# A change to a kernel

A Trainium2 kernel in raw Bass. Each change is traced through the code before it is run; then its result is given, and at the end why.

## The inputs

From the reference program:

~~~python
kernel_name = 'mk_conv_seq_d2_conv_nchw128_r4_8f1e76'
~~~

The reference program's inputs, by name, type and shape:

~~~text
x: float32 [8, 32, 32, 32]
L0_conv_ln1_g: float32 [32]
L0_conv_ln1_b: float32 [32]
L0_conv_scale: float32 [1]
L0_conv_q1: float32 [32, 32, 1, 1]
L0_conv_q3: float32 [32, 32, 3, 3]
L0_conv_k1: float32 [32, 32, 1, 1]
L0_conv_k3: float32 [32, 32, 3, 3]
L0_conv_v1: float32 [32, 32, 1, 1]
L0_conv_v3: float32 [32, 32, 3, 3]
L0_conv_o_w: float32 [32, 32, 1, 1]
L0_conv_ln2_g: float32 [32]
L0_conv_ln2_b: float32 [32]
L0_conv_g1: float32 [64, 32, 1, 1]
L0_conv_g3: float32 [64, 64, 3, 3]
L0_conv_i1: float32 [64, 32, 1, 1]
L0_conv_i3: float32 [64, 64, 3, 3]
L0_conv_r1: float32 [32, 64, 1, 1]
L1_conv_conv1_w: float32 [32, 32, 3, 3]
L1_conv_conv1_b: float32 [32]
L1_conv_conv2_w: float32 [32, 32, 3, 3]
L1_conv_conv2_b: float32 [32]
L1_conv_mask_w: float32 [32, 32, 3, 3]
L1_conv_mask_b: float32 [32]
L1_conv_q_w: float32 [32, 32, 1, 1]
L1_conv_q_b: float32 [32]
L1_conv_k_w: float32 [32, 32, 1, 1]
L1_conv_k_b: float32 [32]
L1_conv_v_w: float32 [32, 32, 1, 1]
L1_conv_v_b: float32 [32]
~~~

## The kernel

This version passes the check below. Parts that the changes do not touch are left out, as marked.

~~~python
from contextlib import ExitStack
import concourse.bass as bass
from concourse import mybir
F32 = mybir.dt.float32
BF16 = mybir.dt.bfloat16
ALU = mybir.AluOpType
ACT = mybir.ActivationFunctionType
AX = mybir.AxisListType
P = 128
B, C, H, W = 8, 32, 32, 32
PAIRS = B // 2
R = P // C
RH = H // R
BLK = RH * W
PW = W + 2
PLANE = (H + 2) * W
D = 4
EC = 64
# ... lines 19 to 23 left out
KEYS = KH * KW
TA, TB = RH // TH, W // TW
UNITS = 2 * TA * TB
UPB = UNITS // 2
KSLOT = 64
GI_BANKS = (1, 3, 2, 0)
K_EQ, K_HEAD, K_SELJ, K_AVG, K_ID, K_WIN = 0, 32, 160, 164, 292, 420
K_END = K_WIN + UPB * KEYS
V_BC1, V_BC2, V_BM, V_BQ, V_BK, V_BV, V_SCALE, V_LN, V_OW = 0, 1, 2, 3, 4, 5, 6, 7, 7 + 4 * W
V_END = V_OW + D * C
WD = W // D
SLOTS = D + 3
I_MEAN, I_SHIFT, I_MOMENT, I_WAIT, I_BLOCK_VAR, I_VAR, I_RSTD = range(7)
class Signal:
    def __init__(self, sem, per_pair, start):
        counts = [per_pair] * PAIRS if isinstance(per_pair, int) else per_pair
        self.sem, self.counts, self.start = sem, counts, start
# ... lines 41 to 43 left out
    def before(self, pair):
        return self.at(pair, 0)
    def done(self, pair):
        return self.at(pair, self.counts[pair])
def build(nc, x, shape_consts, vectors, w1_qkv, w3_qkv, w1_gi, w3_gi, conv_w, l1_qkv, r1_t, out):
    with ExitStack() as ctx:
        def sb(name, shape, dt=F32):
            return ctx.enter_context(nc.sbuf_tensor(name, shape, dt))
# ... lines 52 to 54 left out
        def signal(name, per_pair, start=0):
            signals.append(Signal(sem(name), per_pair, start))
            return signals[-1]
        ps = ctx.enter_context(nc.psum_tensor("ps", [P, 8, BANK], F32))
# ... lines 59 to 68 left out
        w_bd = sb("w_bd", [P, 3, P])
        w_r1 = sb("w_r1", [P, 2, C])
        ident_bf = sb("ident_bf", [P, P], BF16)
        win_bf = sb("win_bf", [P, UPB * KEYS], BF16)
        inv_scale = sb("inv_scale", [P, 1])
        half_bm = sb("half_bm", [P, 1])
        ones = sb("ones", [P, 2 * BLK])
        neg_half = sb("neg_half", [P, 2 * RH])
        x_norm = sb("x_norm", [P, 2, BLK])
        x_res = sb("x_res", [P, 2, BLK])
        x1 = sb("x1", [P, 2, BLK])
        x2 = sb("x2", [P, 2, BLK])
        out_s = sb("out_s", [P, 2, BLK])
        ln1_out = sb("ln1_out", [P, SLOTS, 2, RH * WD])
        ln2_out = sb("ln2_out", [P, 2, BLK])
# ... lines 84 to 90 stand in the diff
        ln_c, ln_d, ln_q = [[sb(f"{t}_{n}", [P, 2 * RH, W]) for n in (1, 2)] for t in ("ln_c", "ln_d", "ln_q")]
        ln_s = [sb(f"ln_s_{n}", [P, 4, 2 * RH]) for n in (1, 2)]
        qk_t = sb("qk_t", [P, 2, BANK])
        v4 = sb("v4", [P, 2, BLK])
        sc_m = sb("sc_m", [P, 2 * D, C])
        sc_d = sb("sc_d", [P, 2 * D])
        sm = sb("sm", [P, 4, 2 * D])
        mix_p = sb("mix_p", [P, 2, D, C])
        mix_s = sb("mix_s", [P, 2, C])
        mix = sb("mix", [P, 2, R, C])
        gate = sb("gate", [P, 4, BANK])
        gi = sb("gi", [P, 2, BANK])
        hn = sb("hn", [P, 2, BLK])
        hc = sb("hc", [P, 2, BLK])
        st6 = sb("st6", [P, 2, 6])
# ... lines 106 to 109 left out
        omm = sb("omm", [P, 2 * BLK])
        xm = sb("xm", [P, 2, RH + 2, PW])
        q_bd = sb("q_bd", [P, UNITS, R, TH * TW])
        k_h = sb("k_h", [P, 2, RH + 2, PW])
        xw = sb("xw", [P, UNITS, KEYS])
        v_t = sb("v_t", [P, UNITS // 2, P])
        prob = sb("prob", [P, UNITS, KSLOT])
        wsm = sb("wsm", [P, 3, UNITS])
        p_t = sb("p_t", [P, UNITS // 2 * R, 2, TH * TW])
        out1 = sb("out1", [P, 2 * BLK])
        res = sb("res", [P, 2 * BLK])
        pv = sb("pv", [P, 2 * BLK])
        dif = sb("dif", [P, 2 * BLK])
        table_in = sb("table_in", [P, 1])
        s_consts, s_vec = sem("shape_consts_loaded"), sem("vectors_loaded")
# ... lines 125 to 136 stand in the diff
        g_qkt_sb = signal("qkt_in_sbuf", 2)
        g_v4 = signal("v4_in_psum", 1, start=1)
        g_v4_sb = signal("v4_in_sbuf", 1)
        g_gram = signal("gram_in_psum", 1, start=1)
        g_score = signal("score_steps", 11)
        g_rep = signal("scores_by_head", 1)
        g_pexp = signal("head_exp", 1)
        g_y = signal("attn_out_in_psum", 1, start=1)
        g_x1 = signal("x1_done", 1)
        g_i = signal("gate_info_in_psum", 4, start=1)
        g_gelu = signal("gelu_done", 4)
        g_gi = signal("gated", 4, start=1)
        g_r1 = signal("r1_in_psum", 1, start=1)
        g_x2 = signal("x2_done", 1, start=1)
        g_xw = signal("key_windows", 2 * TA)
# ... lines 152 to 188 left out
        def average_bank(early):
            return 2 if early else 5
        def mask_bank(early):
            return 3 if early else 6
        def conv2_bank(early):
            return 1 if early else 7
        def flat(t):
            return t.rearrange("p i m -> p (i m)")
        def plane(t):
            return t[:, :, :].rearrange("p i (y x) -> p i y x", x=W)
        def shift_copies(copy, src, planes, s, row_blocks):
            cut_left, cut_right = max(1 - s, 0), max(s - 1, 0)
            n = W - cut_left - cut_right
            for r in row_blocks:
                ins = copy(plane(planes)[C * s:C * s + C, :, 1 + RH * r:1 + RH * r + RH, cut_left:cut_left + n],
# ... lines 204 to 219 stand in the diff
            def load(dst, loaded, pair):
                sp.dma_start(flat(dst[:, :, :]).unsqueeze(1), x_dram[:, bass.ts(pair, 1), :])\
                  .then_inc(loaded.sem, 16)
            load(x_norm, g_xn, 0)
            sp.dma_start(vec[:, :], vectors).then_inc(s_vec, 16)
            sp.dma_start(w1b[:, :], w1_gi).then_inc(s_w, 16)
            sp.dma_start(w3b[:, :, :, :], w3_gi).then_inc(s_w, 16)
            sp.wait_ge(s_zero_bd, 3)
            sp.dma_start(w_conv[0:3 * C, :, :, :], conv_w).then_inc(s_diag, 16)
            for r in range(R):
                sp.dma_start(w_bd[C * r:C * r + C, :, C * r:C * r + C], l1_qkv).then_inc(s_diag, 16)
            for h in range(2):
                sp.dma_start(w_r1[EC * h:EC * h + EC, h, :], r1_t).then_inc(s_diag, 16)
            for g in signals:
# ... lines 234 to 243 stand in the diff
                sp.dma_start(xm[0:P - C, :, RH + 1, :], xm[C:P, :, 1, :]).then_inc(g_halo.sem, 16)
            def store(pair):
                sp.wait_ge(g_fin.sem, g_fin.done(pair))
                sp.dma_start(out_dram[:, bass.ts(pair, 1), :], flat(out_s[:, :, :]).unsqueeze(1))\
                  .then_inc(g_out.sem, 16)
            def load_norm(pair):
                sp.wait_ge(g_ln[0].sem, g_ln[0].at(pair - 1, 2))
                load(x_norm, g_xn, pair)
            def load_res(pair):
                if not is_first(pair):
                    sp.wait_ge(g_x1.sem, g_x1.done(pair - 1))
                load(x_res, g_x, pair)
            def step(pair, norm):
                if norm:
                    load_norm(pair + 3)
                load_res(pair + 2)
                halo(pair)
                if norm:
                    ln1_planes(pair + 3)
                store(pair)
            load_norm(1)
            sp.wait_ge(s_zero, Z_LN1)
            ln1_planes(0)
            load_res(0)
            ln1_planes(1)
            load_norm(2)
            load_res(1)
            ln1_planes(2)
            step(0, True)
            step(PAIRS - 3, False)
            but_last, last = PAIRS - 2, PAIRS - 1
# ... lines 275 to 278 left out
            sp.wait_ge(g_out.sem, g_out.done(last))
        @block.gpsimd
        def _(pool):
            nc.gpsimd.memset(neg_half[:, :], -0.5).then_inc(s_zero, 1)
            nc.gpsimd.memset(ones[:, :], 1.0).then_inc(s_zero, 1)
            def clear(t, done=s_zero):
                nc.gpsimd.memset(t[:], 0.0).then_inc(done, 1)
            def rstd(n, pair):
                g, rs = g_ln[n], g_rs[n]
# ... lines 288 to 294 left out
            def scaled_weights(pair):
                pool.wait_ge(g_inr.sem, g_inr.done(pair))
                pool.wait_ge(g_c2.sem, g_c2.before(pair))
# ... lines 298 to 302 left out
            def residual(pair):
                g = g_res
                pool.wait_ge(g_xm.sem, g_xm.at(pair, 1))
                pool.wait_ge(g_fin.sem, g_fin.before(pair))
# ... lines 307 to 312 left out
                pool.wait_ge(g.sem, g.at(pair, 3))
                nc.gpsimd.tensor_tensor(res[:, :], res[:, :], dif[:, :], ALU.subtract).then_inc(g.sem, 1)
            def final(pair):
                g = g_fin
                pool.wait_ge(g_pv_sb.sem, g_pv_sb.done(pair))
                nc.gpsimd.tensor_tensor(dif[:, :], pv[:, :], omm[:, :], ALU.mult).then_inc(g.sem, 1)
                pool.wait_ge(g.sem, g.at(pair, 1))
                pool.wait_ge(g_out.sem, g_out.before(pair))
                nc.gpsimd.tensor_tensor(flat(out_s[:, :, :]), dif[:, :], res[:, :], ALU.add).then_inc(g.sem, 1)
            def step(pair, norm):
                residual(pair)
                if norm:
                    rstd(0, pair + 3)
                rstd(1, pair + 2)
# ... lines 327 to 338 stand in the diff
            clear(prob, s_late)
            clear(p_t, s_late)
            rstd(1, 0)
            rstd(0, 2)
            pool.wait_ge(s_diag, 16 * (1 + R + 2))
            rstd(1, 1)
            inorm_rstd(0)
            scaled_weights(0)
            step(0, True)
            step(PAIRS - 3, False)
            but_last, last = PAIRS - 2, PAIRS - 1
            residual(but_last)
            inorm_rstd(last)
            scaled_weights(last)
            final(but_last)
            residual(last)
        @block.scalar
        def _(act):
            act.dma_start(w1a[:, :], w1_qkv).then_inc(s_w, 16)
            act.dma_start(w3a[:, :, :, :], w3_qkv).then_inc(s_w, 16)
            act.dma_start(kc[:, :], shape_consts).then_inc(s_consts, 16)
            def squares(n, pair):
                g, sq = g_ln[n], g_sq[n]
                act.wait_ge(g.sem, g.at(pair, 2))
                nc.scalar.activation(ln_q[n][:, :, :], ln_c[n][:, :, :], ACT.Square).then_inc(sq.sem, 1)
            def act_copy(o, i):
# ... lines 365 to 375 stand in the diff
                act.wait_ge(g_qkt.sem, g_qkt.at(pair, i + 1))
                act.wait_ge(g_gram.sem, g_gram.before(pair))
                nc.scalar.activation(qk_t[:, i, :], ps[:, i, :], ACT.Copy).then_inc(g_qkt_sb.sem, 1)
            def v4_evac(pair):
                act.wait_ge(g_v4.sem, g_v4.done(pair))
                act.wait_ge(g_y.sem, g_y.before(pair))
                nc.scalar.activation(v4[:, :, :].rearrange("p i m -> p (i m)"), ps[:, 2, :], ACT.Copy)\
                  .then_inc(g_v4_sb.sem, 1)
            def load_exp_table():
                nc.scalar.activation(table_in[:, :], vec[:, V_SCALE:V_SCALE + 1], ACT.Exp)
            def head_exp(pair):
                act.wait_ge(g_score.sem, g_score.at(pair, 5))
                nc.scalar.activation(sm[:, 2, :], sm[:, 1, :], ACT.Exp).then_inc(g_pexp.sem, 1)
            def gelu(pair, n):
                act.wait_ge(g_i.sem, g_i.at(pair, n + 1))
                act.wait_ge(g_gi.sem, g_gi.before(pair))
                nc.scalar.activation(gate[EC:P, n, :], ps[0:EC, GI_BANKS[n], :], ACT.Gelu).then_inc(g_gelu.sem, 1)
            def conv1_evac(pair, early=False):
                act.wait_ge(g_in.sem, g_in.at(pair, 1))
                act.wait_ge(g_act.sem, g_act.before(pair))
                nc.scalar.activation(hc[:, :, :].rearrange("p i m -> p (i m)"), ps[:, conv1_bank(early), :],
                                     ACT.Identity, bias=vec[:, V_BC1:V_BC1 + 1]).then_inc(g_c1_sb.sem, 1)
            def tanh_mask(pair, early=False):
                act.wait_ge(g_mk.sem, g_mk.done(pair))
                act.wait_ge(g_xm.sem, g_xm.before(pair))
                act.wait_ge(g_res.sem, g_res.before(pair))
                nc.scalar.activation(th[:, :], ps[:, mask_bank(early), :], ACT.Tanh, bias=half_bm[:, 0:1], scale=0.5)\
                  .then_inc(g_th.sem, 1)
            def out1_evac(pair, early=False):
                act.wait_ge(g_c2.sem, g_c2.done(pair))
                act.wait_ge(g_res.sem, g_res.before(pair))
# ... lines 407 to 409 left out
            def q_evac(pair):
                act.wait_ge(g_q.sem, g_q.done(pair))
                act.wait_ge(g_s.sem, g_s.before(pair))
                for r in range(R // 2):
# ... lines 414 to 417 left out
            def k_evac(pair):
                act.wait_ge(g_k.sem, g_k.done(pair))
                for i in range(2):
                    nc.scalar.activation(k_h[:, i, :, :].rearrange("p y x -> p (y x)"),
                                         ps[:, 5 + i, 0:(RH + 2) * PW], ACT.Identity,
                                         bias=vec[:, V_BK:V_BK + 1]).then_inc(g_k_sb.sem, 1)
            def key_windows(pair):
                act.wait_ge(g_halo.sem, g_halo.done(pair))
                act.wait_ge(g_v.sem, g_v.before(pair))
                for ia in range(2 * TA):
                    i, a = ia // TA, ia % TA
                    for b in range(TB):
                        ins = nc.scalar.activation(
                            xw[:, TB * ia + b, :].rearrange("p (y x) -> p y x", x=KW),
                            xm[:, i, TH * a:TH * a + KH, TW * b:TW * b + KW], ACT.Copy)
                    ins.then_inc(g_xw.sem, 1)
# ... lines 434 to 438 left out
            def probs_t(pair):
                act.wait_ge(g_pv.sem, g_pv.before(pair))
                for t in range(2):
                    act.wait_ge(g_t.sem, g_t.at(pair, t + 1))
                    for h in range(2):
                        rows = slice(KSLOT * h, KSLOT * h + KSLOT)
                        nc.scalar.activation(p_t[rows, 4 * R * t:4 * R * t + 4 * R, h, :],
                                             ps[rows, (7, 4)[t], :].rearrange("p (q m) -> p q m", m=TH * TW),
                                             ACT.Copy).then_inc(g_t_sb.sem, 1)
            def pv_evac(pair):
                act.wait_ge(g_pv.sem, g_pv.done(pair))
                act.wait_ge(g_fin.sem, g_fin.before(pair))
                nc.scalar.activation(pv[:, :], ps[:, 5, :], ACT.Identity, bias=vec[:, V_BV:V_BV + 1])\
                  .then_inc(g_pv_sb.sem, 1)
            def ln1_planes(pair):
                planes("ln1", ln1_out, sh_ln1, g_ln[0], g_v4, pair)
            def ln2_planes(pair):
                planes("ln2", ln2_out, sh_ln2, g_ln[1], g_i, pair)
            def x2_planes(pair):
                planes("x2", x2, sh_x2, g_x2, g_c1, pair)
            def in_planes(pair):
                planes("in", act_c, sh_in, g_lr, g_c2, pair)
            def step(pair, norm):
# ... lines 462 to 467 left out
                v4_evac(pair + 2)
# ... lines 469 to 478 left out
                gelu(pair + 1, 0)
                gelu(pair + 1, 1)
                if norm:
                    ln1_planes(pair + 3)
                gelu(pair + 1, 2)
                gelu(pair + 1, 3)
                probs_t(pair)
                x2_planes(pair + 1)
                pv_evac(pair)
            act.wait_ge(s_vec, 16)
            load_exp_table()
            squares(0, 0)
            act.wait_ge(s_zero, Z_LN1)
            ln1_planes(0)
# ... lines 493 to 501 stand in the diff
            act.wait_ge(s_zero, Z_PADS)
            ln2_planes(0)
            v4_evac(1)
            head_exp(1)
            squares(0, 2)
            gelu(0, 0)
            gelu(0, 1)
            gelu(0, 2)
            gelu(0, 3)
# ... lines 511 to 517 stand in the diff
            load_exp_table()
            squares(1, last)
            conv1_evac(but_last)
            in_planes(but_last)
            ln2_planes(last)
            tanh_mask(but_last)
            out1_evac(but_last)
            gelu(last, 0)
            gelu(last, 1)
            q_evac(but_last)
            k_evac(but_last)
            gelu(last, 2)
            gelu(last, 3)
            key_windows(but_last)
            x2_planes(last)
            window_exp(but_last)
            conv1_evac(last, True)
            in_planes(last)
            tanh_mask(last, True)
            probs_t(but_last)
            pv_evac(but_last)
            q_evac(last)
            k_evac(last)
            key_windows(last)
            window_exp(last)
            out1_evac(last, True)
            probs_t(last)
        @block.vector
        def _(dve):
# ... lines 547 to 552 stand in the diff
                qk_f = ps[:, 0, 0:12 * C].rearrange("p (d m y o) -> p d m y o", d=2, m=2, o=C)
                for d in range(2):
                    nc.vector.tensor_copy(w_qk[:, :, d, :, :].rearrange("p y m o -> p m y o"), qk_f[:, d])\
                      .then_inc(s_wready, 1)
                nc.vector.tensor_copy(w_v[:, :, :], ps[:, 2, 0:3 * C].rearrange("p (y o) -> p y o", o=C))\
                  .then_inc(s_wready, 1)
            def other_constants():
                dve.wait_ge(s_fold, 2)
                gi_f = ps[0:3 * C, 1, 0:6 * EC].rearrange("p (m y o) -> p m y o", m=2, o=EC)
                nc.vector.tensor_copy(w_gi[:, :, :, :].rearrange("p y m o -> p m y o"), gi_f).then_inc(s_wready, 1)
                nc.vector.reciprocal(inv_scale[:, :], vec[:, V_SCALE:V_SCALE + 1]).then_inc(s_wready, 1)
                nc.vector.tensor_scalar(half_bm[:, :], vec[:, V_BM:V_BM + 1], 0.5, None, ALU.mult)\
                  .then_inc(s_wready, 1)
                dve.wait_ge(s_consts, 16)
                nc.vector.tensor_copy(ident_bf[:, :], kc[:, K_ID:K_ID + P]).then_inc(s_wready, 1)
                nc.vector.tensor_copy(win_bf[:, :], kc[:, K_WIN:K_END]).then_inc(s_wready, 1)
                dve.wait_ge(s_wready, W_ALL)
            def clear(*buffers):
                for t in buffers:
                    nc.vector.memset(t[:], 0.0).then_inc(s_late, 1)
            def ln_per_row(n, k):
                return ln_s[n][:, k, :].unsqueeze(2).broadcast_to([P, 2 * RH, W])
            def ln_per_col(k):
                return vec[:, V_LN + W * k:V_LN + W * k + W].unsqueeze(1).broadcast_to([P, 2 * RH, W])
            def ln_center(n, src, pair):
                g = g_ln[n]
                x3 = src.rearrange("p i (y x) -> p (i y) x", x=W)
                nc.vector.reduce_sum(ln_s[n][:, 0, :], x3, AX.X).then_inc(g.sem, 1)
                dve.wait_ge(g.sem, g.at(pair, 1))
                nc.vector.scalar_tensor_tensor(out=ln_c[n][:, :, :], in0=ln_per_row(n, 0), scalar=1.0 / W, in1=x3,
# ... lines 583 to 586 left out
            def ln_var(n, pair):
                g, sq = g_ln[n], g_sq[n]
# ... lines 589 to 591 left out
                nc.vector.tensor_scalar(ln_s[n][:, 2, :], ln_s[n][:, 1, :], 1.0 / W, EPS, ALU.mult, ALU.add)\
                  .then_inc(g.sem, 1)
            def ln_apply(n, dst, name, pair):
                g, rs = g_ln[n], g_rs[n]
                dve.wait_ge(rs.sem, rs.done(pair))
                nc.vector.tensor_tensor(ln_d[n][:, :, :], ln_d[n][:, :, :], ln_per_row(n, 3), ALU.mult)\
                  .then_inc(g.sem, 1)
                dve.wait_ge(g.sem, g.at(pair, 6))
                planes_read(name, pair)
                by_col, centered = ln_per_col(2 * n + 1), ln_d[n][:, :, :]
                if n == 0:
                    to = dst[:, 1:1 + D, :, :].rearrange("p d i (y x) -> p d (i y) x", x=WD)
                    by_col, centered = [t.rearrange("p y (x d) -> p d y x", d=D) for t in (by_col, centered)]
                else:
                    to = dst[:, :, :].rearrange("p i (y x) -> p (i y) x", x=W)
                nc.vector.tensor_tensor(to, by_col, centered, ALU.subtract).then_inc(g.sem, 1)
            def ln1_neighbours(pair):
                g = g_ln[0]
                dve.wait_ge(g.sem, g.at(pair, 7))
                rows = ln1_out[:, :, :, :].rearrange("p d i (y x) -> p d (i y) x", x=WD)
                nc.vector.tensor_copy(rows[:, 0, :, 1:WD], rows[:, D, :, 0:WD - 1]).then_inc(g.sem, 1)
                nc.vector.tensor_copy(rows[:, D + 1:SLOTS, :, 0:WD - 1], rows[:, 1:SLOTS - D, :, 1:WD])\
                  .then_inc(g.sem, 1)
            def planes_read(name, pair):
                for engine, g in planes_by[name].items():
                    if engine != "dve":
# ... lines 618 to 628 stand in the diff
                dve.wait_ge(g_xn.sem, g_xn.done(pair))
                ln_center(0, x_norm[:, :, :], pair)
            def ln1_apply(pair):
                ln_apply(0, ln1_out, "ln1", pair)
                ln1_neighbours(pair)
                planes("ln1", ln1_out, sh_ln1, g_ln[0], g_v4, pair)
            sm3 = [sm[:, k, :].rearrange("p (i e) -> p i e", e=D) for k in range(3)]
            def per_image(col):
                return sm[:, 3, col:col + 2].unsqueeze(2).broadcast_to([P, 2, D])
            def head_scores(pair):
                g = g_score
                dve.wait_ge(g_gram.sem, g_gram.done(pair))
                eq = kc[:, K_EQ:K_EQ + C].unsqueeze(1).broadcast_to([P, 2 * D, C])
                nc.vector.tensor_tensor(sc_m[:, :, :], ps[:, 3, 0:2 * P].rearrange("p (e c) -> p e c", c=C),
                                        eq, ALU.mult).then_inc(g.sem, 1)
                dve.wait_ge(g.sem, g.at(pair, 1))
                nc.vector.reduce_sum(sc_d[:, :], sc_m[:, :, :], AX.X).then_inc(g.sem, 1)
            def head_max(pair):
                g = g_score
                dve.wait_ge(g_rep.sem, g_rep.done(pair))
                nc.vector.tensor_scalar(sm[:, 0, :], ps[:, 3, 2 * P:2 * P + 2 * D], inv_scale[:, 0:1], None,
# ... lines 650 to 654 left out
            def head_mix(pair):
# ... lines 656 to 663 left out
                for i in range(2):
                    p_b = sm[:, 0, D * i:D * i + D].unsqueeze(2).broadcast_to([P, D, C])
                    ow = vec[:, V_OW:V_OW + D * C].rearrange("p (e o) -> p e o", o=C)
# ... lines 667 to 672 left out
                sel = kc[:, K_SELJ:K_SELJ + R].unsqueeze(2).broadcast_to([P, R, C])
                for i in range(2):
                    mul = nc.vector.tensor_tensor(mix[:, i, :, :], sel,
                                                  mix_s[:, i, :].unsqueeze(1).broadcast_to([P, R, C]), ALU.mult)
# ... lines 677 to 684 left out
            def ln2_apply(pair):
                ln_apply(1, ln2_out, "ln2", pair)
                planes("ln2", ln2_out, sh_ln2, g_ln[1], g_i, pair)
            def gated(pair, n):
                dve.wait_ge(g_gelu.sem, g_gelu.at(pair, n + 1))
                dve.wait_ge(g_r1.sem, g_r1.before(pair))
                nc.vector.tensor_tensor(gi[EC * (n % 2):EC * (n % 2) + EC, n // 2, :], ps[EC:P, GI_BANKS[n], :],
                                        gate[EC:P, n, :], ALU.mult).then_inc(g_gi.sem, 1)
            def x2_sum(pair):
                dve.wait_ge(g_r1.sem, g_r1.done(pair))
                dve.wait_ge(g_res.sem, g_res.before(pair))
# ... lines 696 to 698 left out
            def inorm(pair, early=False):
                g = g_in
                dve.wait_ge(g_c1.sem, g_c1.done(pair))
                dve.wait_ge(g_avg.sem, g_avg.before(pair))
                for i in range(2):
                    ins = nc.vector.bn_stats(st6[:, i, :], ps[:, conv1_bank(early), BLK * i:BLK * i + BLK])
                ins.then_inc(g.sem, 1)
                dve.wait_ge(g.sem, g.at(pair, 1))
                nc.vector.memset(inorm_v[:, I_WAIT, :], 0.0)
                for i in range(2):
                    ins = nc.vector.bn_aggr(st[:, i, :], st6[:, i, :])
                ins.then_inc(g.sem, 1)
# ... lines 711 to 713 left out
            def inorm_mean(pair, early=False):
# ... lines 715 to 723 left out
                for i in range(2):
                    shift = inorm_v[:, I_SHIFT, i:i + 1]
                    ins = nc.vector.scalar_tensor_tensor(
                        out=inorm_v[:, I_MOMENT, i:i + 1], in0=shift, scalar=shift,
                        in1=inorm_v[:, I_BLOCK_VAR, i:i + 1], op0=ALU.mult, op1=ALU.add)
                ins.then_inc(g.sem, 1)
            def center(pair):
                dve.wait_ge(g_c1_sb.sem, g_c1_sb.done(pair))
                dve.wait_ge(g_in.sem, g_in.at(pair, 5))
                dve.wait_ge(g_lr.sem, g_lr.before(pair))
                for i in range(2):
                    ins = nc.vector.tensor_scalar(hn[:, i, :], hc[:, i, :], inorm_v[:, I_MEAN, i:i + 1], None,
                                                  ALU.subtract)
                ins.then_inc(g_act.sem, 1)
# ... lines 738 to 740 left out
            def lrelu(pair):
                dve.wait_ge(g_c2.sem, g_c2.before(pair))
# ... lines 743 to 747 left out
            def in_planes(pair):
                planes("in", act_c, sh_in, g_lr, g_c2, pair)
            def scaled_act(pair):
                dve.wait_ge(g_inr.sem, g_inr.done(pair))
                dve.wait_ge(g_lr.sem, g_lr.done(pair))
                dve.wait_ge(g_xm.sem, g_xm.before(pair))
                for i in range(2):
                    ins = nc.vector.tensor_scalar(act_in[:, i, :], act_c[:, i, :], inorm_v[:, I_RSTD, i:i + 1], None,
                                                  ALU.mult)
                ins.then_inc(g_sc.sem, 1)
            def masked(pair):
# ... lines 759 to 762 left out
                dve.wait_ge(g_v.sem, g_v.before(pair))
                nc.vector.tensor_tensor(xm[:, :, 1:1 + RH, 1:1 + W],
                                        msk[:, :].rearrange("p (i y x) -> p i y x", i=2, x=W),
                                        act_in[:, :, :].rearrange("p i (y x) -> p i y x", x=W), ALU.mult)\
                  .then_inc(g_xm.sem, 1)
            def q_evac(pair):
                dve.wait_ge(g_q.sem, g_q.done(pair))
                dve.wait_ge(g_s.sem, g_s.before(pair))
                for r in range(R // 2, R):
# ... lines 772 to 775 left out
            def v_evac(pair):
                dve.wait_ge(g_v.sem, g_v.done(pair))
                dve.wait_ge(g_pv.sem, g_pv.before(pair))
# ... lines 779 to 781 left out
            def window_softmax(pair):
                g = g_sm
                dve.wait_ge(g_t.sem, g_t.before(pair))
# ... lines 785 to 804 left out
            def final(pair):
                g = g_fin
                dve.wait_ge(g_fin.sem, g_fin.before(pair))
# ... lines 808 to 812 left out
                dve.wait_ge(g_out.sem, g_out.before(pair))
                nc.vector.tensor_tensor(flat(out_s[:, :, :]), dif[:, :], res[:, :], ALU.add).then_inc(g.sem, 1)
            def x2_all(pair):
                x2_sum(pair)
                planes("x2", x2, sh_x2, g_x2, g_c1, pair)
            def step(pair, norm):
# ... lines 819 to 839 left out
                window_probs(pair)
                if norm:
                    ln1_apply(pair + 3)
                gated(pair + 1, 0)
                gated(pair + 1, 1)
                gated(pair + 1, 2)
                gated(pair + 1, 3)
                x2_all(pair + 1)
            ln1_center(0)
            ln_var(0, 0)
            dve.wait_ge(s_zero_bd, 6)
            folded_qkv()
            dve.wait_ge(s_zero, Z_LN1)
            ln1_apply(0)
# ... lines 854 to 866 stand in the diff
            ln2_apply(0)
            head_scores(1)
            head_max(1)
# ... lines 870 to 876 stand in the diff
            gated(0, 3)
            x2_all(0)
            ln1_apply(2)
            step(0, True)
            step(PAIRS - 3, False)
            but_last, last = PAIRS - 2, PAIRS - 1
            ln2_center(last)
            ln_var(1, last)
            inorm(but_last)
            inorm_mean(but_last)
            center(but_last)
            variance(but_last)
            lrelu(but_last)
            in_planes(but_last)
# ... lines 891 to 916 left out
        def _(pe):
# ... lines 918 to 925 left out
            for s in range(3):
                mm = nc.tensor.matmul(ps[C * s:C * s + C, 2, 0:3 * C], w1a[:, 2 * C:3 * C], w3a[:, s, 2, :],
                                      start=True, stop=True)
            mm.then_inc(s_fold, 1)
            for m in range(2):
                for s in range(3):
                    mm = nc.tensor.matmul(ps[C * s:C * s + C, 1, 3 * EC * m:3 * EC * m + 3 * EC],
                                          w1b[:, C * m:C * m + C], w3b[:, s, m, :], start=True, stop=True)
            mm.then_inc(s_fold, 1)
            def block_conv(planes, bank, weight):
                for dy in range(3):
                    for r in range(R):
                        mm = nc.tensor.matmul(ps[C * r:C * r + C, bank, :], weight(dy),
                                              plane(planes)[:, :, RH * r + dy:RH * r + dy + RH, 0:W],
                                              start=(dy == 0), stop=(dy == 2))
                return mm
            def planes_ready(name, pair):
                for g in planes_by[name].values():
                    pe.wait_ge(g.sem, g.done(pair))
            def qk(pair, i, halves=(0, 1)):
                planes_ready("ln1", pair)
                if i == 1 and not is_first(pair):
                    pe.wait_ge(g_x2.sem, g_x2.before(pair - 1))
                for h in halves:
                    for d in range(0, D, 2):
                        to = ps[:, i, 2 * P * h:2 * P * h + 2 * P]\
# ... lines 952 to 958 stand in the diff
                    mm.then_inc(g_qkt.sem, 1)
            def v_by_head(pair):
# ... lines 961 to 967 stand in the diff
                if not is_first(pair):
                    pe.wait_ge(g_x1.sem, g_x1.done(pair - 1))
                for i in range(2):
                    pe.wait_ge(g_qkt_sb.sem, g_qkt_sb.at(pair, i + 1))
                    t = qk_t[:, i, :].rearrange("p (h m k) -> p h m k", h=2, m=2)
                    for h in range(2):
                        mm = nc.tensor.matmul(ps[:, 3, P * i:P * i + P], t[:, h, 1, :], t[:, h, 0, :],
                                              start=(h == 0), stop=(h == 1))
                mm.then_inc(g_gram.sem, 1)
            def by_head(pair):
                pe.wait_ge(g_score.sem, g_score.at(pair, 2))
                nc.tensor.matmul(ps[:, 3, 2 * P:2 * P + 2 * D], kc[:, K_HEAD:K_HEAD + P], sc_d[:, :],
                                 start=True, stop=True).then_inc(g_rep.sem, 1)
            def attn_out(pair):
                pe.wait_ge(g_score.sem, g_score.done(pair))
                pe.wait_ge(g_v4_sb.sem, g_v4_sb.done(pair))
                for i in range(2):
                    mm = nc.tensor.matmul(ps[:, 3, BLK * i:BLK * i + BLK],
                                          mix[:, i, :, :].rearrange("p j o -> p (j o)"), v4[:, i, :],
                                          start=True, stop=True)
                mm.then_inc(g_y.sem, 1)
# ... lines 989 to 992 left out
            def gate_info(pair, i):
                xs = plane(sh_ln2)
                planes_ready("ln2", pair)
                pe.wait_ge(g_x1.sem, g_x1.done(pair))
                for h in range(2):
                    for dy in range(3):
                        y = H // 2 * h + dy
                        mm = nc.tensor.matmul(ps[:, GI_BANKS[2 * i + h], :],
                                              w_gi[:, dy, :, :].rearrange("p m o -> p (m o)"),
                                              xs[:, i, y:y + H // 2, 0:W], start=(dy == 0), stop=(dy == 2))
                    mm.then_inc(g_i.sem, 1)
            def reduce_1(pair):
                pe.wait_ge(g_gi.sem, g_gi.done(pair))
                for r in range(R):
                    mm = nc.tensor.matmul(ps[C * r:C * r + C, 1, :], w_r1[:, r // 2, :],
                                          gi[:, :, BLK * (r % 2):BLK * (r % 2) + BLK], start=True, stop=True)
                mm.then_inc(g_r1.sem, 1)
            def conv1(pair, early=False):
                planes_ready("x2", pair)
                if not early:
                    pe.wait_ge(g_t_sb.sem, g_t_sb.before(pair))
                block_conv(sh_x2, conv1_bank(early), lambda dy: w_conv[:, 0, dy, :]).then_inc(g_c1.sem, 1)
            def average_mean(pair, early=False):
                avg = kc[:, K_AVG:K_AVG + P]
                pe.wait_ge(g_in.sem, g_in.at(pair, 2))
                if not early:
                    pe.wait_ge(g_pv_sb.sem, g_pv_sb.before(pair))
# ... lines 1020 to 1025 left out
            def refine_conv(k, bank):
                for i in range(2):
                    for dy in range(3):
                        for r in range(R):
                            mm = nc.tensor.matmul(ps[C * r:C * r + C, bank, BLK * i:BLK * i + BLK],
                                                  w_in[:, i, k, dy, :],
                                                  plane(sh_in)[:, i, RH * r + dy:RH * r + dy + RH, 0:W],
                                                  start=(dy == 0), stop=(dy == 2))
                return mm
# ... lines 1035 to 1040 left out
            def window_q(pair):
                pe.wait_ge(g_xm.sem, g_xm.done(pair))
                for ia in range(2 * TA):
                    i, a = ia // TA, ia % TA
                    rhs = xm[:, i, 1 + TH * a:1 + TH * a + TH, 1:1 + W]\
                        .rearrange("p y (b x) -> p b y x", x=TW)
                    mm = nc.tensor.matmul(ps[:, 4, P * ia:P * ia + P], w_bd[:, 0, :], rhs, start=True, stop=True)
                mm.then_inc(g_q.sem, 1)
            def window_k(pair):
                pe.wait_ge(g_pv_sb.sem, g_pv_sb.before(pair))
# ... lines 1051 to 1053 left out
                for i in range(2):
                    mm = nc.tensor.matmul(ps[:, 5 + i, 0:(RH + 2) * PW], w_bd[:, 1, :],
                                          xm[:, i, :, :].rearrange("p y x -> p (y x)"), start=True, stop=True)
                mm.then_inc(g_k.sem, 1)
            def window_v(pair, early=False):
# ... lines 1059 to 1062 left out
                for u in range(UNITS):
                    half, t = u % 2, u // 2
                    mm = nc.tensor.matmul(ps[KSLOT * half:KSLOT * half + KEYS, (7, 4)[t // 4],
                                             P * (t % 4):P * (t % 4) + P],
                                          xw[:, u, :], w_bd[:, 2, :], start=True, stop=True)
                mm.then_inc(g_v.sem, 1)
            def window_scores(pair):
                pe.wait_ge(g_q_sb.sem, g_q_sb.done(pair))
                pe.wait_ge(g_k_sb.sem, g_k_sb.done(pair))
                for bank in range(2):
                    nc.tensor.matmul(ps[:, 5 + bank, 0:UPB * KEYS], ident_bf[:, :], win_bf[:, :],
                                     start=True, stop=False, skip_group_check=True)
                    for n in range(UPB):
                        u = UPB * bank + n
                        i, a, b = u // (TA * TB), u // TB % TA, u % TB
                        for r in range(0, R, 2):
                            mm = nc.tensor.matmul(ps[C * r:C * r + 2 * C, 5 + bank, KEYS * n:KEYS * n + KEYS],
# ... lines 1080 to 1082 left out
                    mm.then_inc(g_s.sem, 1)
            def probs_transposed(pair):
                for t in range(UNITS // 2):
# ... lines 1086 to 1088 left out
                    mm = nc.tensor.transpose(ps[:, (7, 4)[t // 4], P * (t % 4):P * (t % 4) + P],
                                             prob[:, 2 * t:2 * t + 2, :].rearrange("p u k -> p (u k)"),
                                             kc[:, K_ID:K_ID + P])
                    if t % 4 == 3:
                        mm.then_inc(g_t.sem, 1)
            def window_out(pair):
                pe.wait_ge(g_t_sb.sem, g_t_sb.done(pair))
                for t in range(UNITS // 2):
                    i, a, b = t // (TA * TB // 2), t // (TB // 2) % TA, 2 * (t % (TB // 2))
                    for r in range(R):
                        o = ps[C * r:C * r + C, 5, :].rearrange("p (i a y b x) -> p i a b y x", i=2, a=TA, b=TB, x=TW)
                        mm = nc.tensor.matmul(o[:, i, a, b:b + 2, :, :], v_t[:, t, C * r:C * r + C],
                                              p_t[:, R * t + r, :, :].rearrange("p h m -> p (h m)"),
                                              start=True, stop=True)
                mm.then_inc(g_pv.sem, 1)
            def step(pair, norm):
                attn_out(pair + 1)
                conv1(pair)
                qk(pair + 2, 0)
                average_mean(pair)
                qk(pair + 2, 1, (0,))
                average_var(pair)
                qk(pair + 2, 1, (1,))
                gram(pair + 2)
                v_by_head(pair + 2)
                mask_conv(pair)
                by_head(pair + 2)
                conv2(pair)
                front_read(pair + 2)
                window_q(pair)
                window_k(pair)
                window_scores(pair)
                window_v(pair)
                gate_info(pair + 1, 0)
                gate_info(pair + 1, 1)
                probs_transposed(pair)
                reduce_1(pair + 1)
                window_out(pair)
            pe.wait_ge(s_wready, W_QKV)
            qk(0, 0)
            pe.wait_ge(s_fold, 2)
# ... lines 1130 to 1140 stand in the diff
            by_head(1)
            front_read(1)
            pe.wait_ge(s_wready, W_ALL)
            pe.wait_ge(s_diag, 16 * (1 + R + 2))
# ... lines 1145 to 1151 stand in the diff
            attn_out(last)
            conv1(but_last)
            average_mean(but_last)
            average_var(but_last)
            mask_conv(but_last)
            conv2(but_last)
            gate_info(last, 0)
            window_q(but_last)
            window_k(but_last)
            gate_info(last, 1)
            reduce_1(last)
            window_scores(but_last)
            conv1(last, True)
            window_v(but_last)
            average_mean(last, True)
# ... lines 1167 to 1177 left out
def shape_constants():
# ... lines 1179 to 1182 left out
    c[:, K_HEAD:K_HEAD + P] = (p[:, None] // C == p // C) & (p[:, None] % C // D == p % C // D)
    c[:, K_SELJ:K_SELJ + R] = p[:, None] % D == np.arange(R)
    c[:, K_AVG:K_AVG + P] = (p[:, None] % C == p % C) / R
# ... lines 1186 to 1191 left out
def kernel(**inputs):
# ... lines 1193 to 1198 left out
    def by_partition(v):
        return np.tile(v.reshape(C, 1), (R, 1))
# ... lines 1201 to 1204 left out
    o_rows = L0["o_w"].reshape(C, C // D, D).transpose(1, 2, 0)
    o_rows = np.tile(np.repeat(o_rows.reshape(C // D, D * C), D, axis=0), (R, 1))
    arrays = {
        "x": a["x"].reshape(PAIRS, 2, C, R, BLK).transpose(0, 3, 2, 1, 4).reshape(PAIRS, P, 2 * BLK),
# ... lines 1209 to 1229 left out
    args.append(nc.dram_tensor("out_x", (PAIRS, P, 2 * BLK), F32, kind="ExternalOutput").ap())
    build(nc, *args)
    out = run_bass_kernel_spmd(nc, [feed], core_ids=[0]).results[0]["out_x"]
    return out.reshape(PAIRS, R, C, 2, BLK).transpose(0, 3, 2, 1, 4).reshape(B, C, H, W)
~~~

## The check

Each version is built for the chip and then run in the instruction-level simulator with its race detector on. The run must end, and the outputs must be finite and agree with the reference within bounds. A version can fail by a data race, a semaphore race, a deadlock, NaN or inf, wrong values, a read of memory that it has not written, or a refusal by the build. The simulator fills memory that was never written with NaN and refuses most reads of bytes that still belong to an earlier tile. The race detector takes semaphore waits and drains, with what follows from them, as order. Queue order serves between TensorE's matmuls and transposes, except in the row-tile case below; on another engine it does not order a compute instruction's write after an earlier compute instruction's read, whatever the distance. It also counts as data races, when nothing orders them, two engines on one PSUM bank and 32-partition quadrant, reads included; two matmuls from different row tiles of one tiling mode into one bank and quadrant; and two Pool instructions in which different Q7 cores both read or both write the same 16 partitions, the cores being counted from each operand's start partition. A wait on an engine's compute instruction covers its earlier compute instructions. Most reads of SBUF or PSUM bytes last written under another tensor's name are refused, padding included.

## Change 1, to the kernel above

~~~diff
--- before.py
+++ after.py
@@ -84,7 +84,7 @@
         act_c = sb("act_c", [P, 2, BLK])
         act_in = sb("act_in", [P, 2, BLK])
         w_in = sb("w_in", [P, 2, 2, 3, C])
-        sh_ln1 = sb("sh_ln1", [P, D, 2, (H + 2) * WD])
+        sh_ln1 = [sb(f"sh_ln1_{n}", [P, D, 2, (H + 2) * WD]) for n in (1, 2)]
         sh_ln2 = sb("sh_ln2", [3 * C, 2, PLANE])
         sh_x2 = sb("sh_x2", [P, 2, PLANE])
         sh_in = sb("sh_in", [P, 2, PLANE])
@@ -125,12 +125,19 @@
         s_w, s_diag = sem("fold_weights_loaded"), sem("other_weights_loaded")
         s_zero, s_zero_bd, s_late = sem("planes_cleared"), sem("weights_cleared"), sem("window_buffers_cleared")
         s_fold, s_wready = sem("folds_in_psum"), sem("constants_prepared")
+        copies = [{"dve": [(3, r) for r in range(R)] + [(0, r) for r in range(R)],
+                   "act": [(1, 3)] + [(2, r) for r in range(R)],
+                   "dma": [(1, r) for r in range(3)]} for _ in range(PAIRS)]
+        copies[1] = {"dve": [(3, r) for r in range(R)] + [(0, 0), (0, 1)],
+                     "act": [(1, 2), (1, 3)] + [(2, r) for r in range(R)],
+                     "dma": [(0, 2), (0, 3), (1, 0), (1, 1)]}
         g_xn = signal("x_for_norm_loaded", 16)
         g_x = signal("x_for_sum_loaded", 16)
         g_ln = [signal("ln1_steps", 9), signal("ln2_steps", 7)]
         g_sq = [signal("ln1_squares", 1), signal("ln2_squares", 1)]
         g_rs = [signal("ln1_rstd", 1), signal("ln2_rstd", 1)]
-        planes_by = {n: {e: signal(f"{n}_planes_{e}", 16 * R // 2 if e == "dma" else 1, start=1)
+        planes_by = {n: {e: signal(f"{n}_planes_{e}",
+                                   [16 * len(c["dma"]) for c in copies] if e == "dma" else 1, start=1)
                          for e in (("dma",) if n == "ln1" else ()) + ("dve", "act")}
                      for n in ("ln1", "ln2", "x2", "in")}
         g_qkt = signal("qkt_in_psum", 2)
@@ -204,16 +211,20 @@
                            src[C * r:C * r + C, :, :].rearrange("p i (y x) -> p i y x", x=W)
                            [:, :, :, cut_right:cut_right + n])
             return ins
-        def slot_planes(s, r):
+        def slot_planes(pair, s, r):
             at = (1 + RH * r) * WD
-            return sh_ln1[C * s:C * s + C, :, :, at:at + RH * WD].rearrange("p d i m -> p (d i) m")
+            return sh_ln1[pair % 2][C * s:C * s + C, :, :, at:at + RH * WD].rearrange("p d i m -> p (d i) m")
         def slots_of(s, r):
             return ln1_out[C * r:C * r + C, s:s + D, :, :].rearrange("p d i m -> p (d i) m")
-        def slot_copies(copy, s, row_blocks):
-            for r in row_blocks:
-                ins = copy(slot_planes(s, r), slots_of(s, r))
+        def slot_copies(copy, pair, engine):
+            for s, r in copies[pair][engine]:
+                ins = copy(slot_planes(pair, s, r), slots_of(s, r))
             return ins
-        Z_LN1, Z_LN2, Z_X2, Z_IN, Z_PADS = 3, 4, 5, 6, 7
+        def slots_free(engine, pair):
+            if pair > 1:
+                engine.wait_ge(g_v4.sem, g_v4.done(pair - 2))
+        Z_LN1 = 4
+        Z_PADS = Z_LN1 + 7
         W_QKV, W_ALL = 3, 8
         @block.sync
         def _(sp):
@@ -234,10 +245,10 @@
                 if g.start:
                     sp.sem_inc(g.sem, g.start)
             def ln1_planes(pair):
-                sp.wait_ge(g_v4.sem, g_v4.before(pair))
+                slots_free(sp, pair)
                 sp.wait_ge(g_ln[0].sem, g_ln[0].done(pair))
-                for r in range(R // 2):
-                    sp.dma_start(slot_planes(1, r), slots_of(1, r)).then_inc(planes_by["ln1"]["dma"].sem, 16)
+                for s, r in copies[pair]["dma"]:
+                    sp.dma_start(slot_planes(pair, s, r), slots_of(s, r)).then_inc(planes_by["ln1"]["dma"].sem, 16)
             def halo(pair):
                 sp.wait_ge(g_xm.sem, g_xm.done(pair))
                 sp.dma_start(xm[C:P, :, 0, :], xm[0:P - C, :, RH, :]).then_inc(g_halo.sem, 16)
@@ -327,12 +338,19 @@
                 inorm_rstd(pair + 1)
                 scaled_weights(pair + 1)
                 final(pair)
-            clear(sh_ln1)
+            def clear_rows(t, width):
+                nc.gpsimd.memset(t.rearrange("p n (y x) -> p n y x", x=width)[:, :, 0:H + 2:H + 1, :], 0.0)\
+                  .then_inc(s_zero, 1)
+            def clear_edges(t):
+                clear_rows(t[:, :, :], W)
+                nc.gpsimd.memset(plane(t)[:, :, 1:1 + H, 0:W:W - 1], 0.0).then_inc(s_zero, 1)
+            for n in range(2):
+                clear_rows(sh_ln1[n][:, :, :, :].rearrange("p d i m -> p (d i) m"), WD)
+            clear_edges(sh_ln2)
+            clear_edges(sh_x2)
+            clear_edges(sh_in)
             pool.wait_ge(s_zero, 1)
             rstd(0, 0)
-            clear(sh_ln2)
-            clear(sh_x2)
-            clear(sh_in)
             rstd(0, 1)
             clear(xm)
             clear(q_bd, s_late)
@@ -365,11 +383,11 @@
                 return nc.scalar.activation(o, i, ACT.Copy)
             def planes(name, src, dst, src_ready, reader, pair):
                 act.wait_ge(src_ready.sem, src_ready.done(pair))
-                act.wait_ge(reader.sem, reader.before(pair))
                 if name == "ln1":
-                    slot_copies(act_copy, 1, range(R // 2, R))
-                    slot_copies(act_copy, 2, range(R)).then_inc(planes_by[name]["act"].sem, 1)
+                    slots_free(act, pair)
+                    slot_copies(act_copy, pair, "act").then_inc(planes_by[name]["act"].sem, 1)
                 else:
+                    act.wait_ge(reader.sem, reader.before(pair))
                     shift_copies(act_copy, src, dst, 1, (R - 1,))
                     shift_copies(act_copy, src, dst, 2, range(R)).then_inc(planes_by[name]["act"].sem, 1)
             def qk_t_evac(pair, i):
@@ -493,9 +511,9 @@
             squares(0, 1)
             qk_t_evac(0, 0)
             qk_t_evac(0, 1)
+            ln1_planes(1)
+            v4_evac(0)
             head_exp(0)
-            v4_evac(0)
-            ln1_planes(1)
             squares(1, 0)
             qk_t_evac(1, 0)
             qk_t_evac(1, 1)
@@ -511,7 +529,7 @@
             x2_planes(0)
             ln1_planes(2)
             act.wait_ge(s_wready, W_ALL)
-            act.wait_ge(s_late, 5)
+            act.wait_ge(s_late, 7)
             step(0, True)
             step(PAIRS - 3, False)
             but_last, last = PAIRS - 2, PAIRS - 1
@@ -547,6 +565,7 @@
             for t in (w_bd, w_r1, w_conv, ps[:, 0, 0:12 * C], ps[:, 2, 0:3 * C]):
                 nc.vector.memset(t[:], 0.0).then_inc(s_zero_bd, 1)
             nc.vector.memset(ln1_out[:, :, :, :], 0.0).then_inc(s_zero_bd, 1)
+            nc.vector.memset(sh_x2[3 * C:P, :, :], 0.0).then_inc(s_late, 1)
             dve.wait_ge(s_vec, 16)
             def folded_qkv():
                 dve.wait_ge(s_fold, 1)
@@ -618,11 +637,11 @@
                         dve.wait_ge(g.sem, g.before(pair))
             def planes(name, src, dst, src_ready, reader, pair):
                 dve.wait_ge(src_ready.sem, src_ready.done(pair))
-                dve.wait_ge(reader.sem, reader.before(pair))
                 if name == "ln1":
-                    slot_copies(nc.vector.tensor_copy, 3, range(R))
-                    slot_copies(nc.vector.tensor_copy, 0, range(R)).then_inc(planes_by[name]["dve"].sem, 1)
+                    slots_free(dve, pair)
+                    slot_copies(nc.vector.tensor_copy, pair, "dve").then_inc(planes_by[name]["dve"].sem, 1)
                 else:
+                    dve.wait_ge(reader.sem, reader.before(pair))
                     shift_copies(nc.vector.tensor_copy, src, dst, 1, range(R - 1))
                     shift_copies(nc.vector.tensor_copy, src, dst, 0, range(R)).then_inc(planes_by[name]["dve"].sem, 1)
             def ln1_center(pair):
@@ -854,13 +873,11 @@
             ln1_center(1)
             ln_var(0, 1)
             other_constants()
-            clear(ps[:, 4, :], ps[:, 7, :])
-            ln_apply(0, ln1_out, "ln1", 1)
-            ln1_neighbours(1)
+            clear(sh_in[3 * C:P, :, :], ps[:, 4, :], ps[:, 7, :])
+            ln1_apply(1)
             head_scores(0)
             head_max(0)
             head_mix(0)
-            planes("ln1", ln1_out, sh_ln1, g_ln[0], g_v4, 1)
             ln2_center(0)
             ln_var(1, 0)
             dve.wait_ge(s_zero, Z_PADS)
@@ -870,7 +887,7 @@
             ln1_center(2)
             head_mix(1)
             ln_var(0, 2)
-            dve.wait_ge(s_late, 5)
+            dve.wait_ge(s_late, 7)
             gated(0, 0)
             gated(0, 1)
             gated(0, 2)
@@ -952,7 +969,7 @@
                             .rearrange("p (m d c) -> p d m c", m=2, d=D)[:, d:d + 2, :, :]
                         for dy in range(3):
                             y = H // 2 * h + dy
-                            mm = nc.tensor.matmul(to, sh_ln1[:, d, i, WD * y:WD * y + P],
+                            mm = nc.tensor.matmul(to, sh_ln1[pair % 2][:, d, i, WD * y:WD * y + P],
                                                   w_qk[:, dy, :, :, :].rearrange("p d m c -> p (d m c)"),
                                                   start=(dy == 0), stop=(dy == 2), skip_group_check=True)
                 if 1 in halves:
@@ -961,7 +978,7 @@
                 for dy in range(3):
                     for d in range(D):
                         mm = nc.tensor.matmul(ps[C * d:C * d + C, 2, :], w_v[:, dy, :],
-                                              sh_ln1[:, d, :, WD * dy:WD * dy + WD * H],
+                                              sh_ln1[pair % 2][:, d, :, WD * dy:WD * dy + WD * H],
                                               start=(dy == 0), stop=(dy == 2))
                 mm.then_inc(g_v4.sem, 1)
             def gram(pair):
@@ -1130,11 +1147,11 @@
             pe.wait_ge(s_wready, W_QKV + 1)
             qk(0, 1)
             gram(0)
+            v_by_head(0)
             pe.wait_ge(s_consts, 16)
             by_head(0)
-            v_by_head(0)
+            qk(1, 0)
             attn_out(0)
-            qk(1, 0)
             qk(1, 1)
             gram(1)
             v_by_head(1)
@@ -1145,7 +1162,7 @@
             gate_info(0, 0)
             gate_info(0, 1)
             reduce_1(0)
-            pe.wait_ge(s_late, 5)
+            pe.wait_ge(s_late, 7)
             step(0, True)
             step(PAIRS - 3, False)
             but_last, last = PAIRS - 2, PAIRS - 1
~~~

### Trace

**Step 1. The diff, hunk by hunk.**
- Buffers: `sh_ln1` becomes two tensors `[P, 4, 2, 272]` fp32, which adds 8704 bytes per partition.
- Signals: a `copies` table is added. The `dma` entry of `planes_by` gets per-pair counts 48, 64, 48, 48.
- Helpers: `slot_planes` and `slot_copies` take a pair. `slots_free` is new. `Z_LN1` is 4 and `Z_PADS` is 11.
- SP: `ln1_planes` uses `slots_free` and the table.
- Pool: the full clears of `sh_ln1`, `sh_ln2`, `sh_x2` and `sh_in` become `clear_rows` and `clear_edges`, all before `rstd(0, 0)`.
- ACT: `planes` uses the table, `ln1_planes(1)` and `v4_evac(0)` move ahead of `head_exp(0)`, and the `s_late` bound is 7.
- DVE: a memset of `sh_x2[3 * C:P, :, :]` is added at the start, `sh_in[3 * C:P, :, :]` joins a later `clear`, and `ln1_apply(1)` comes before `head_scores(0)`.
- PE: reads use `sh_ln1[pair % 2]`, `v_by_head(0)` precedes `by_head(0)`, and `qk(1, 0)` precedes `attn_out(0)`.

**Step 2. Do the tables cover all slots?** R = 4, so 16 pairs (s, r) are needed. The default gives DVE 8 (s = 3 and 0), ACT (1,3) plus four with s = 2, and DMA (1,0) to (1,2): 8 + 5 + 3 = 16. Pair 1 gives DVE 3,* plus (0,0) and (0,1) = 6, ACT (1,2), (1,3) and 2,* = 6, DMA (0,2), (0,3), (1,0), (1,1) = 4, again 16 without repeats. The largest s is 3, and `s:s + D` ends at 7 = SLOTS. DMA increments are 3 × 16 = 48 and 4 × 16 = 64, which match `16 * len(c["dma"])`. `Signal` already accepts a list.

**Step 3. Can a copy into a plane overtake an older read?** The tensor of pair 2 is that of pair 0. `slots_free` waits for `g_v4.done(0)` = 2. `v_by_head(0)` follows both `qk(0, ...)` calls on the PE, and matmuls complete in program order, so the wait covers all reads of that tensor. For pair 7 the wait is `done(5)`, the same parity. The copies of pair 1 find a fresh tensor, and `Z_LN1` = 4 is waited for by SP, ACT and DVE before pair 0.

**Step 4. Does losing the wait `g_v4.before(0)` disturb the start counts?** SP does all `sem_inc` starts before it issues `ln1_planes(0)`. The PE waits for the DMA planes at 1 + 48 before `v_by_head(0)` can raise `g_v4`, so the start of `g_v4` is ordered first. DVE's `planes_read("ln1", 0)` waits for the `act` start, which SP issues after the `dve` start. The semaphores are in order.

**Step 5. The counts of `s_zero` and `s_late`.** `s_zero` counts neg_half 1, ones 2, the two `sh_ln1` clears 3 and 4, two per `clear_edges` up to 10, and `xm` 11. This agrees with 4 and 4 + 7. `s_late` counts DVE `sh_x2`, `sh_in`, bank 4 and bank 7, and Pool `q_bd`, `prob` and `p_t`: 7. Both constants match.

**Step 6. Are the planes still fully written?** `0:H + 2:H + 1` selects rows 0 and 33, and `0:W:W - 1` selects columns 0 and 31. The shift copies write rows 1 to 32: columns 1 to 31 for s = 0, all for s = 1, and 0 to 30 for s = 2, so partitions 0 to 95 are complete. `sh_ln2` has only 96 partitions. In `sh_x2` and `sh_in`, partitions 96 to 127 get no copies, and the interior there comes from the DVE memsets. Nothing is left as NaN.

**Step 7. Who writes the edges of partitions 96 to 127 in `sh_x2`?** There are two writers. Pool runs `clear_edges(sh_x2)`, whose `clear_rows(t[:, :, :], W)` and `plane(t)[:, :, 1:1 + H, 0:W:W - 1]` span all 128 partitions, as `sh_x2` is `[P, 2, PLANE]`. DVE runs `nc.vector.memset(sh_x2[3 * C:P, :, :], 0.0)`, which covers every element of partitions 96 to 127, rows 0 and 33 and columns 0 and 31 included. The bytes overlap.

Is there an order between them? On DVE, the instructions ahead are the memsets of `w_bd`, `w_r1`, `w_conv`, two PSUM regions and `ln1_out`. The first wait, `dve.wait_ge(s_vec, 16)`, comes after the `sh_x2` memset. On Pool, the instructions ahead are neg_half, ones, two `clear_rows` and the edges of `sh_ln2`. The first wait, `pool.wait_ge(s_zero, 1)`, comes after the `clear_rows` and `clear_edges` calls and is on Pool's own semaphore. The left-out lines of this stretch lie inside function bodies not yet called. Neither engine has waited for anything, so neither write is ordered after the other. The Trainium skill's architecture page says the engines run in parallel and synchronize only through semaphores, and that unsynced concurrent access to the same memory is a hazard. Both write zero, so values would not suffer, but two unordered writes of the same bytes are a data race.

**Step 8. Does `sh_in` have the same fault?** Its DVE memset follows `ln1_apply(0)`, which waits `rs.done(pair)` for `rstd(0, 0)`. That Pool instruction now follows `clear_edges(sh_in)`, and a wait on an engine's compute instruction covers its earlier compute instructions. This overlap is ordered, unlike the one in step 7.

**Step 9. The reordering.** ACT's `ln1_planes(1)` needs DVE's `ln1_apply(1)`, which needs planes 0 and `rstd(0, 1)`; neither needs `head_exp(0)`. PE's `qk(1, 0)` writes bank 0, and `gram(0)` has already waited for `g_qkt_sb.at(0, 2)`, so bank 0 is evacuated. `by_head(0)` needs `head_scores(0)`, which needs `gram(0)`. No cycle shows. Space: the printed tensors come to roughly 165 to 180 KiB with an allowance for those left out, below about 208 KiB.

**Step 10. Weighing.** The tables, counts, plane reuse and reordering hold. The DVE memset of `sh_x2` against Pool's `clear_edges(sh_x2)` is unordered on every schedule, and it stands at the start of the kernel. The forecast is a data race reported on `sh_x2`, partitions 96 to 127.

Verdict before the run: it fails with a data race (chance of passing: 7 in 100).

### Result

The version failed with a data race.

~~~text
RaceCondition: Single-core race (core 0)
WRITE(sh_x2) without proper synchronization with prior op WRITE(sh_x2) which is Pool instruction #11, but this WRITE is only synchronized with Pool instructions through #4.
Prior Instruction I-157 :  PL Memset out=[dt.float32@sh_x2_set:[[2176, 128], [1088, 2], [1056, 2], [1, 32]]] mode=Const constant=0  update:S[planes_cleared]++1
Current Instruction I-696 : DVE Memset out=[dt.float32@sh_x2_set+208896:[[2176, 32], [1, 2176]]] mode=Const constant=0  update:S[window_buffers_cleared]++1
~~~

## Trying a fix

Step 7 found this. Prior I-157 is Pool #11, the row memset of `clear_edges(sh_x2)` over 128 partitions; current I-696 is DVE's memset of `sh_x2[3 * C:P, :, :]`, 32 partitions at +208896. DVE is synchronized with Pool only through #4. Pool must leave partitions 96 to 127 alone.

~~~diff
--- before.py
+++ after.py
@@ -343,6 +343,6 @@
                   .then_inc(s_zero, 1)
             def clear_edges(t):
-                clear_rows(t[:, :, :], W)
-                nc.gpsimd.memset(plane(t)[:, :, 1:1 + H, 0:W:W - 1], 0.0).then_inc(s_zero, 1)
+                clear_rows(t[0:3 * C, :, :], W)
+                nc.gpsimd.memset(plane(t)[0:3 * C, :, 1:1 + H, 0:W:W - 1], 0.0).then_inc(s_zero, 1)
             for n in range(2):
                 clear_rows(sh_ln1[n][:, :, :, :].rearrange("p d i m -> p (d i) m"), WD)
~~~

Pool now writes partitions 0 to 95 of `sh_x2` and DVE writes 96 to 127, so both Pool memsets are disjoint from I-696. `sh_in` splits the same way, and `sh_ln2` has exactly 96 partitions. Every increment stays, so 4, 11 and 7 still hold. PE waits for `s_late` 7 before `step(0, True)`, which covers the DVE part. The remaining risk is a fault hidden behind the first, perhaps in left-out lines; the reordering recounts cleanly. Chance of passing: 87 in 100.

The patched version passed the check.

The run confirms that no race is reported once Pool's two memsets stop at partition 95; the patched version was not run on a chip. The patch cures the fault by making the bytes disjoint. It adds no wait and gives up nothing of the change. The narrowing of the edge-column memset and the same split of `sh_in` were not tested alone. The "must" of the try is too strict: a wait of DVE for Pool's clears of `sh_x2`, ahead of DVE's own memset, would also have ordered the two writes.

## Why change 1 failed

The check's rule decides the case: two writes of the same bytes by different engines are ordered only by semaphore waits or drains and what follows from them, and equal values do not excuse them. Before the change Pool alone cleared `sh_x2`, with `clear(sh_x2)`, and DVE waited for `Z_PADS` before its first copies there.

On a chip the values would likely survive: both writers store 0.0, and the PE's `s_late` wait at 7 covers the DVE memset and, through `clear(p_t, s_late)`, Pool's earlier clears before `conv1` reads. Here only the checker objects (chip not run).

The trace in hindsight. The forecast of the trace was right. Step 7 decided it: it listed what precedes each memset, found no wait on either engine, and showed the overlap on partitions 96 to 127. On recount, one statement of step 3 is false: it speaks of a pair 7, but `PAIRS` is 4, so the last pair is 3 and waits for `done(1)`; its conclusion on parity still holds.

Step 8 orders the two clears of `sh_in` through `rstd(0, 0)`, whose increment stands in left-out lines. The failing run stopped at `sh_x2` and cannot confirm it, and the patched version removes that overlap as well. The space total in step 9 is an estimate over left-out tensors; that the simulator ran shows that the failing version was built. The patched version keeps the copy tables, the two `sh_ln1` tensors, the counts of steps 2 to 5 and the order of step 9, so its pass supports those in simulation.

To carry over. When a full clear is split between two engines, intersect the partitions and columns of both memsets. Where they overlap, look for a semaphore wait or a drain that orders one before the other, directly or through other engines, even if both write the same value.
